# A change to a kernel

A Trainium2 kernel in Tile. Each change is traced through the code before it is run; then its result is given, and at the end why.

## The inputs

From the reference program:

~~~python
kernel_name = 'mk_conv_seq_d4_conv_nchw256_6ddeb5'
~~~

The reference program's inputs, by name, type and shape:

~~~text
x: float32 [16, 256, 28, 28]
L0_conv_weights: float32 [256, 256, 3, 3]
L0_conv_gamma: float32 [256]
L0_conv_beta: float32 [256]
L1_conv_a_move: float32 [256]
L1_conv_a_alpha1: float32 [256]
L1_conv_a_alpha2: float32 [256]
L1_conv_a_w: float32 [256, 256, 3, 3]
L1_conv_a_bn1: float32 [4, 256]
L1_conv_a_bn2: float32 [4, 256]
L1_conv_a_scale: float32 [256]
L1_conv_a_se_w1: float32 [32, 256]
L1_conv_a_se_b1: float32 [32]
L1_conv_a_se_w2: float32 [256, 32]
L1_conv_a_se_b2: float32 [256]
L1_conv_f_move: float32 [256]
L1_conv_f_alpha2: float32 [256]
L1_conv_f_w: float32 [256, 256]
L1_conv_f_bn1: float32 [4, 256]
L1_conv_f_bn2: float32 [4, 256]
L1_conv_f_scale: float32 [256]
L1_conv_f_se_w1: float32 [32, 256]
L1_conv_f_se_b1: float32 [32]
L1_conv_f_se_w2: float32 [256, 32]
L1_conv_f_se_b2: float32 [256]
L2_conv_w1: float32 [256, 256, 3, 3]
L2_conv_w2: float32 [256, 256, 3, 3]
L2_conv_g1: float32 [256]
L2_conv_b1: float32 [256]
L2_conv_g2: float32 [256]
L2_conv_b2: float32 [256]
L2_conv_g3: float32 [256]
L2_conv_b3: float32 [256]
L2_conv_a1: float32 [256]
L2_conv_a2: float32 [256]
L2_conv_a3: float32 [256]
L3_conv_Wq: float32 [64, 256]
L3_conv_Wk: float32 [64, 256]
L3_conv_Wv: float32 [64, 256]
L3_conv_Wp: float32 [256, 64]
~~~

## The kernel

This version passes the check below. Parts that the changes do not touch are left out, as marked.

~~~python
from contextlib import ExitStack
import concourse.bass as bass
import concourse.tile as tile
from concourse import mybir
from concourse.masks import make_identity
from concourse._compat import with_exitstack
F32 = mybir.dt.float32
FR = mybir.dt.float32r
F16 = mybir.dt.float16
BF16 = mybir.dt.bfloat16
I16 = mybir.dt.int16
I32 = mybir.dt.int32
AF = mybir.ActivationFunctionType
ALU = mybir.AluOpType
AX = mybir.AxisListType
ET = mybir.EngineType
PSUM = bass.MemoryType.PSUM
P = 128
B = 16
S = 28
N = S * S
HN = N // 2
HR = S // 2
K9 = 256 * 9
# ... lines 25 to 31 stand in the diff
NC_ = N // MC
EPS = 1e-5
PACK = 4095.0
SAFE = 3.2e6
ROUND = 1.5 * 2**23
LIMIT = 1e18
VECS = (
    ["g0", "b0", "a_move", "a_alpha1", "a_alpha2"]
# ... lines 40 to 42 left out
    + ["f_scale", "g1", "b1", "g2", "b2", "g3", "b3", "a1", "a2", "a3"]
# ... lines 44 to 49 left out
def forward(ctx: ExitStack, tc: tile.TileContext, d: dict, out: bass.AP, careful: bool):
    nc = tc.nc
    V, A, T = nc.vector, nc.scalar, nc.tensor
    const = ctx.enter_context(tc.tile_pool(name="const", bufs=1))
    wpool = ctx.enter_context(tc.tile_pool(name="wpool", bufs=1))
    small = ctx.enter_context(tc.tile_pool(name="small", bufs=3))
    xpool = ctx.enter_context(tc.tile_pool(name="xpool", bufs=1))
    dram = ctx.enter_context(tc.tile_pool(name="dram", bufs=1, space=bass.MemoryType.DRAM))
    vec = const.tile([P, len(VECS), 2], F32, name="vec")
    nc.gpsimd.dma_start(out=vec, in_=d["vecs"])
    def pv(name):
        return vec[:, VECS.index(name), :]
    ones = const.tile([P, 1], F32, name="ones")
# ... lines 63 to 69 stand in the diff
        return t
    CHUNKS = [(k, g) for g in range(3) for k in range(2)]
    rounding, unrounding = (const.tile([P, 1], F32, name=n) for n in ("rounding", "unrounding"))
    for t, c in ((rounding, ROUND), (unrounding, -ROUND)):
        nc.gpsimd.memset(t, c)
    doubts = const.tile([P, 4 * NB + 10], F32, name="doubts")
    nc.gpsimd.memset(doubts, 0.0)
    PIECE = K9 // 3
    nonzero = None if careful else const.tile([P, 18], F32, name="nonzero")
    def vtile(name):
        return const.tile([P, 2], F32, name=name)
    def tt(o, a, b, op):
        V.tensor_tensor(o, a, b, op)
        return o
    def rsqrt(name, v, half=None, beside=None):
        r, t = (const.tile(list(v.shape), F32, name=name + q) for q in ("_r", "_t"))
        A.activation(t, v, AF.Sqrt)
        if beside:
            beside()
        V.reciprocal(r, t)
        tt(t, r, r, ALU.mult)
        if half is not None:
            tt(r, r, half, ALU.mult)
        else:
            V.tensor_scalar(r, r, -0.5, None, ALU.mult)
        tt(t, t, v, ALU.mult)
        V.scalar_tensor_tensor(r, t, -3.0, r, ALU.add, ALU.mult)
        return r
    class Moments:
        def __init__(self, name, early, late, early_count):
            self.parts = const.tile([P, 2, early, 6], F32, tag="parts", name=name + "_parts")
            self.fin = const.tile([P, 2, 3 + 6 * late], F32, name=name + "_fin")
            self.mv = const.tile([P, 2, 2], F32, name=name + "_mv")
            self.early, self.count, self.name = early, float(early_count), name
        def part(self, at, k):
            return self.parts[:, k, at, :] if at < self.early else self.fin[:, k, 6 * (at - self.early) + 3:][:, 0:6]
        def gather(self):
            nc.gpsimd.memset(self.fin[:, :, 0:1], self.count)
            for k in range(2):
                V.bn_aggr(self.fin[:, k, 1:3], self.parts[:, k].rearrange("p c s -> p (c s)"))
            V.tensor_scalar(self.fin[:, :, 2:3], self.fin[:, :, 2:3], self.count, None, ALU.mult)
        def doubt(self, out):
            n = 0
            for p in (self.parts[:, 0].rearrange("p c s -> p (c s)"), self.fin[:, 0, 3:]):
# ... lines 114 to 117 left out
                nc.gpsimd.tensor_tensor(q, q, p[:, :, 0], ALU.mult)
                nc.gpsimd.tensor_tensor(q, q, p[:, :, 2], ALU.add)
                nc.gpsimd.tensor_scalar(q, q, 1.0 / SAFE, None, ALU.mult)
        def __call__(self):
# ... lines 122 to 128 stand in the diff
            tt(e, sf, sf, ALU.mult)
# ... lines 130 to 150 stand in the diff
        if sf is not None:
            tt(e, sf, sf, ALU.mult)
            V.tensor_scalar(e, e, 1e-30, 1.0 / EPS, ALU.max, ALU.mult)
            V.reciprocal(e, e)
            m, var = moments()
            v, mean = tt(v, var, e, ALU.add), lambda: m
        else:
            v, mean = moments()
        A.activation(t, v, AF.Sqrt)
        tt(gm, mean(), gamma, ALU.mult)
# ... lines 161 to 165 left out
        return gamma, tt(c, c, t, ALU.add)
# ... lines 167 to 170 left out
    def packed_weights(pool, **kw):
        return pool.tile([P, 6, 3, P], SIGNS, name="wpk", **kw)
# ... lines 173 to 175 left out
    def load_ahead(steps, n, now=True):
        for s in steps[:n] if now else ():
            s.load()
        return [lambda s=s, t=t: (s.work(), t.load() if t else None)[0] for s, t in zip(steps, steps[n:] + [None] * n)]
# ... lines 180 to 192 left out
    def weight_sums(room, src, total, at):
        parts = const.tile([P, 2, 3], F32, name=f"abs_{at}")
# ... lines 195 to 218 left out
        i, r0, rows = block
# ... lines 220 to 224 left out
    def sign_layer(pads, w, temp, room, sign, post, steps, moments, blocks, together=1):
# ... lines 226 to 229 left out
        def products(*js):
            for j in js:
                pss[j] = conv_ps()
            for n, (k, g) in enumerate(CHUNKS):
                for j, (h, r0, rows) in ((j, p) for j in js for p in pieces(blocks[j])):
                    for t in range(3):
                        r, c = divmod(3 * g + t, 3)
                        r += r0
                        T.matmul(
                            pss[j][:, n // size if careful else h, :rows * S].rearrange("p (a b) -> p a b", b=S),
                            lhsT=w[:, n, t, :], rhs=pads[:, blocks[j][0] % 2, k, r:r + rows, c:c + S],
                            start=(n % size == 0 and t == 0), stop=(n % size == size - 1 and t == 2),
                        )
# ... lines 243 to 258 left out
        late = None
        gathered = False
        with tc.manual_schedule(engines={ET.PE, ET.Activation, ET.DVE, ET.SP}):
            sign_image(0)
            for j, block in enumerate(blocks):
# ... lines 264 to 273 left out
                for p in range(len(pieces(block))):
# ... lines 275 to 277 left out
                    late = step() if step else None
# ... lines 279 to 282 left out
        assert not steps and not late
    def inner(pad, k, r0=0, r1=S):
        return pad[:, k, 1 + r0:1 + r1, 1:S + 1]
    def img(ap):
        return ap.rearrange("p (a b) -> p a b", b=S)
    def combine(name, a, f, c=0.0):
        v = vtile(name)
# ... lines 290 to 293 left out
    sf0, sf1, sf2 = vtile("sf0"), vtile("sf1"), vtile("sf2")
    w0 = packed_weights(wpool, tag="wa")
    n0d = [dram.tile([P, 2, N], I16, name=f"n0d_{b}") for b in range(B)]
    x2d = [dram.tile([P, 2, N], F32, name=f"x2d_{b}") for b in range(B)]
    x2 = [None] * B
    def room_x2(b, pool=xpool, bufs=3):
        x2[b] = pool.tile([P, 2, N], F32, tag="x2", name=f"x2_{b}", bufs=bufs)
    def load_x2(b, *room):
        room_x2(b, *room)
        nc.sync.dma_start(out=x2[b], in_=x2d[b])
    with tc.tile_pool(name="ps_conv", bufs=3, space=PSUM) as psc, \
            tc.tile_pool(name="ps_sm", bufs=2, space=PSUM) as pss:
        def conv_ps():
            return psc.tile([P, 2, 512], F32, tag="cv", name="cv")
        idle = const.tile([P, 512], BF16, name="idle")
        def keep_busy(n):
            ps = pss.tile([P, 512], F32, tag="sm", name="unused")
# ... lines 311 to 317 stand in the diff
                    xs[b] = ph.tile([P, 2, N], F32, tag="xs", name=f"xs{b}", bufs=4)
                for r0, r1 in rows:
                    n = slice(r0 * S, r1 * S)
                    nc.sync.dma_start(out=xs[b][:, :, n], in_=d["x"][b][:, :, n])
                if integers:
                    ns[b] = ph.tile([P, 2, N], I16, tag="n", name=f"n{b}", bufs=2)
                    nc.sync.dma_start(out=ns[b], in_=n0d[b])
            def sign0(b, rows, out):
                for k in range(2):
                    A.activation(out(k), img(xs[b][:, k, :])[:, rows], AF.Sign, saturate=False)
                if rows.stop == S and b + 3 < B:
                    load_x(b + 3)
            def temp(tag):
                return ph.tile([P, HN if careful else N], F32, tag=tag, name=tag, bufs=2)
            def room0(block, part):
                b, r0, rows = block
                if part:
                    return ph.tile([P, 2, HN], F32, tag="rn", name="ab", bufs=2)[:, :, :rows * S]
                if r0 == 0:
                    ns[b] = ph.tile([P, 2, N], I16, tag="n", name=f"n{b}", bufs=2)
                return ns[b][:, :, r0 * S:(r0 + rows) * S]
            signs = sign_weights(ph, w0, d["w0"], ("yu", 6), sg=("t1", 2))
            nc.gpsimd.memset(idle, 0.0)
            keep_busy(10)
            top, bottom = ((0, HR + 1),), ((HR + 1, S),)
# ... lines 343 to 345 left out
            for step in signs[1:]:
                step.load()
            load_x(1, rows=top + bottom)
            load_x(2)
# ... lines 350 to 356 stand in the diff
            fw = [ph.tile([P, 2, 256], FR, name=f"fw_{i}") for i in range(2)]
            def w1_step(k, c):
                sts, parts = [], []
                def load():
                    sts.append(xpool.tile([P, 3, 256], F32, tag="x2", name="st", bufs=3))
                    nc.sync.dma_start(out=sts[0], in_=d["w1"][k, :, c::3, :])
                def sums_of_taps():
# ... lines 364 to 370 left out
                    for u, (w, f) in enumerate(((st[:, 0, :], 1.0), (s, 0.5), (m, 0.5), (st[:, 2, :], -1.0))):
                        parts.append((w, f, *(x[:, k, c, u, :] for x in w1)))
                def high():
                    for w, f, hi, lo in parts:
                        A.activation(hi, w, AF.Copy, scale=f * UP)
                def low():
                    for w, f, hi, lo in parts:
                        V.scalar_tensor_tensor(
                            lo, w, f * UP, hi.bitcast(F32) if careful else hi, ALU.mult, ALU.subtract
                        )
                return Step(load, sums_of_taps), high, low
            def fw_step():
                sts = []
                def load():
                    sts.append(xpool.tile([P, 3, 256], F32, tag="x2", name="stf", bufs=3))
# ... lines 386 to 388 left out
            s_bn, c_bn = (const.tile([P, 4, 2], F32, name=q) for q in ("s_bn", "c_bn"))
            s1, s2, s3, s4 = (s_bn[:, i, :] for i in range(4))
            c1, c2, c3, c4 = (c_bn[:, i, :] for i in range(4))
            cc, zb2 = vtile("cc"), vtile("zb2")
            ra1, ra2, rf2, us1, ns1 = (vtile(q) for q in ("ra1", "ra2", "rf2", "us1", "ns1"))
            mix_x, mix_y, mix_c = (const.tile([P, 2, 2], F32, name=n) for n in ("mix_x", "mix_y", "mix_c"))
# ... lines 395 to 404 stand in the diff
                )
                for i, n in enumerate(("a_alpha2", "f_alpha2")):
                    nc.gpsimd.tensor_copy(doubts[:, 4 * NB + 6 + 2 * i:4 * NB + 8 + 2 * i], pv(n))
                v = const.tile([P, 4, 2], F32, name="v_bn")
                for i, bn in enumerate(bns):
                    V.tensor_scalar(v[:, 2 * i:2 * i + 2], bn[:, 3::4], EPS, None, ALU.add)
                r = rsqrt("bn", v)
                for i, bn in enumerate(bns):
                    two = slice(2 * i, 2 * i + 2)
                    tt(s_bn[:, two], bn[:, 0::4], r[:, two], ALU.mult)
# ... lines 415 to 420 stand in the diff
                V.tensor_scalar(ns1, s1, -1.0 / UP, None, ALU.mult)
                tt(zb2, c2, pv("f_move"), ALU.add)
                for g, (q, scale) in enumerate((("a", pv("a_scale")), ("f", pv("f_scale")))):
                    V.tensor_scalar(mix_x[:, g], scale, 1.0 / N, None, ALU.mult)
                    V.tensor_scalar(mix_y[:, g], scale, -1.0 / N, 1.0 / N, ALU.mult, ALU.add)
                tt(mix_c[:, 1], pv("f_scale"), c2, ALU.mult)
            def gate_weights():
                for g, q in enumerate("af"):
                    rows = slice(32 * g, 32 * g + 32)
# ... lines 430 to 434 left out
            def room_sums():
                return xpool.tile([P, PIECE], F32, tag="x2", name="sts", bufs=3)
            signs2, sums0 = sign_weights(xpool, w2a, d["w2a"], ("x2", 3), tmp=ph), weight_sums(room_sums, d["w0_rows"], sf0, 0)
            w1_steps = [w1_step(k, c) for k in range(2) for c in range(3)]
            ahead = load_ahead([t for s, *three in zip((w for w, _, _ in w1_steps), sums0, signs2) for t in (s, *three)] + [fw_step()], 2)
            steps = [constants]
            for (_, high, low), taps, add_up, sign in zip(w1_steps, ahead[0::3], ahead[1::3], ahead[2::3]):
# ... lines 442 to 446 left out
            def post0(block, ab):
                b, r0, rows = block
                for mo in range(2):
                    for h, _, m in pieces(block):
                        V.bn_stats(mom.part(first_part(block) + h, mo), ab[:, mo, h * HN:h * HN + m * S])
                if r0 + rows == S:
                    nc.gpsimd.dma_start(out=n0d[b], in_=ns[b])
                return ()
            mom = block_moments("l0", PARTS)
# ... lines 456 to 466 left out
                ps = pss.tile([64, 2], F32, tag="sm", name="hid")
# ... lines 468 to 474 left out
            vs = ph.tile([P, 2, 4, 2, HR, S + 2], FR, tag="vs", name="vs")
# ... lines 476 to 501 left out
            def enter(b, k, sc):
                x = xs[b][:, k, :]
                V.scalar_tensor_tensor(
                    x, ns[b][:, k, :], sc[:, k:k + 1], x, ALU.mult, ALU.add,
                    accum_out=sums_of(b + 1)[0][:, 0, k:k + 1],
# ... lines 507 to 519 left out
            def widen(b, u, copy=A.copy):
                if not careful:
                    v, w = (
                        t[:, b % 2, u].rearrange("p k i c -> p (k i c)") for t in (vs, vs16)
# ... lines 524 to 531 left out
            def conv(b, mo, u, ps, parts=range(2)):
                for part in parts:
                    w, v = w1[part], (vs16, vs)[part]
                    for k in range(2):
                        for c in range(3):
                            T.matmul(
                                ps.rearrange("p (a b) -> p a b", b=S),
                                lhsT=w[:, k, c, u, mo * P:(mo + 1) * P],
                                rhs=v[:, b % 2, u, k, :, c:c + S],
                                start=((part, k, c) == (0, 0, 0)),
                                stop=((part, k, c) == (1, 1, 2)),
                            )
            uvs = wpool.tile([P, 2, 2, HN], F32, tag="wa", name="uvs")
            ys, us = {}, {}
            pairs = {}
            def conv_pair(b, mo, i, u, parts=range(2)):
# ... lines 548 to 553 stand in the diff
                    for i, u in enumerate((1, 2)):
                        conv(0, 0, u, ps[:, i, :HN], (part,))
            def sum_pair_a(b, mo):
                t = temp("t1")[:, :HN]
                A.activation(
                    t, pairs[b, mo, True][:, 0, :HN], AF.Identity, bias=c1[:, mo:mo + 1], scale=us1[:, mo:mo + 1]
                )
                pairs[b, mo] = t
            def sum_pair_b(b, mo):
                ps, t = pairs.pop((b, mo, True)), pairs.pop((b, mo))
                uv = uvs[:, mo]
# ... lines 565 to 572 stand in the diff
                for i in rows:
                    V.scalar_tensor_tensor(
                        two[:, i], ps[:, i, :HN].rearrange("p (a b) -> p a b", b=S), us1[:, mo:mo + 1],
                        uv[:, i].rearrange("p (a b) -> p a b", b=S), ALU.mult, ALU.add,
                    )
            def prelu(y, alpha, beta, mo, total):
                if careful:
                    V.scalar_tensor_tensor(
                        y, relu_neg(y), beta[:, mo:mo + 1], y, ALU.mult, ALU.add, accum_out=total
                    )
                else:
                    V.scalar_tensor_tensor(y, y, pv(alpha)[:, mo:mo + 1], y, ALU.mult, ALU.max, accum_out=total)
            def prelu_y(b, mo):
                prelu(ys[b, mo], "a_alpha2", ra2, mo, sums_of(b + 1)[1][:, 0, mo:mo + 1])
            BOTH, ONE, TWO = slice(0, 2), slice(0, 1), slice(1, 2)
            def hidden_x(t, some=BOTH):
                p = small.tile([P, 2, 2], F32, tag="g0", name="g0")
                tt(p[:, some], sums_of(t)[0][:, some], mix_x[:, some], ALU.mult)
                return p
            def hidden_a(t, p, some=BOTH):
                r = small.tile([P, 2, 2], F32, tag="g1", name="g1")
# ... lines 594 to 596 left out
            def hidden_b(t, sums, some=BOTH):
                h = hidden[t % 3]
                for g, ps in list(enumerate(sums))[some]:
                    rows = slice(32 * g, 32 * g + 32)
                    A.activation(h[rows, g:g + 1], ps, AF.Relu, bias=b_1[rows])
                return h
            def gates(h, f=None, some=BOTH):
                ps = pss.tile([P, 2, 2], F32, tag="sm", name="gate")
                g = small.tile([P, 2, 2], F32, tag="gate", name="gates")
                for k in range(2):
                    T.matmul(ps[:, k, some], lhsT=w_2[:, k * P:(k + 1) * P], rhs=h[:, some], start=True, stop=True)
                A.activation(g.rearrange("p i k -> p k i")[:, :, some], ps[:, :, some], AF.Sigmoid)
                if f is not None:
                    return tt(f, g[:, 1], s_bn[:, 3], ALU.mult)
                tt(g[:, some], g[:, some], s_bn[:, 1::2][:, some], ALU.mult)
                return g
# ... lines 613 to 615 left out
            def branch1_b(b, k):
# ... lines 617 to 619 left out
                V.scalar_tensor_tensor(
                    x2[b][:, k, :], xs[b][:, k, :], bi0[:, k:k + 1], ys.pop((b, k)), ALU.add, ALU.mult,
                    accum_out=sums_of(b + 2)[0][:, 1, k:k + 1],
# ... lines 623 to 639 left out
            def unit_u(b, mo, u=None):
                m, ps = slice(mo, mo + 1), us[b, mo][:, :, :HN]
                if u is None:
                    u = full("yu", f"u{b}_{mo}", 6)
                A.activation(halves(u), ps, AF.Identity, bias=c3[:, m], scale=s3[:, m])
                us[b, mo] = u
            def unit_b(b, mo):
                prelu(us[b, mo], "f_alpha2", rf2, mo, sums_of(b + 2)[1][:, 1, mo:mo + 1])
# ... lines 648 to 658 left out
            def products(x, bias, y, out, op=ALU.add):
                V.scalar_tensor_tensor(full("rn", "product", 2), x, bias, y, op, ALU.mult, accum_out=out)
            def squares2(b, k):
                squares(x2[b][:, k, :], shift[:, k:k + 1], sum_sq[:, k, b:b + 1])
            sum_x2, sum_sq = (const.tile([P, 2, B], F32, name=q) for q in ("sum_x2", "sum_sq"))
            shift = vtile("shift")
            def iteration(b):
# ... lines 666 to 738 left out
                for late in lates:
                    late()
                if one:
                    conv1x1(b - 1)
            def last_iteration(b):
                conv_pair(b, 0, 0, 1)
                conv_pair(b, 0, 1, 2)
                for k in range(2):
                    unit_u(b - 2, k)
                prelu_y(b - 1, 1)
                for k in range(2):
                    unit_b(b - 2, k)
                sum_pair_a(b, 0)
                h = hidden_b(b, hidden_a(b, hidden_x(b)))
                conv_pair(b, 0, 0, 0)
                sum_pair_b(b, 0)
                g = gates(h)
                for k in range(2):
                    branch1_a(b - 1, k, g[:, 0])
                conv_pair(b, 0, 1, 3)
# ... lines 759 to 762 left out
                conv_pair(b, 1, 0, 1)
# ... lines 764 to 768 left out
                prelu_y(b, 0)
                conv_pair(b, 1, 1, 2)
                for k in range(2):
                    unit_u(b - 1, k)
# ... lines 773 to 786 stand in the diff
                rows_out(b, 1, (1,))
                prelu_y(b, 1)
                keep_busy(10)
                h = hidden_a(B, px, ONE)
                branch2(b - 1, 1, g[:, 1])
                return h
            sc0 = bi0 = zb1 = nbi0 = None
# ... lines 794 to 804 stand in the diff
                widen(0, 1)
                widen(0, 2, V.tensor_copy)
                nbi0 = combine("nbi0", bi0, -1.0)
                tt(mix_c[:, 0], pv("a_scale"), bi0, ALU.mult)
# ... lines 809 to 819 left out
                g = gates(hidden_b(B, h, ONE), some=ONE)
                keep_busy(14)
# ... lines 822 to 826 left out
                conv1x1(b)
                sv, su = (q[:, 1] for q in sums_of(B + 1))
                sum_vv, sum_uv, m1, v1, d1 = (vtile(q) for q in ("svv", "suv", "l1_m", "l1_v", "l1_d"))
                of_g, without_g = (const.tile([P, 2, 2], F32, name=n) for n in ("of_g", "without_g"))
# ... lines 831 to 865 stand in the diff
                    tt(t, of_g, g.unsqueeze(1).to_broadcast([P, 2, 2]), ALU.mult)
                    tt(dqg[:, 0:2], t, without_g, ALU.add)
                    tt(w, dqg[:, 0:2], dqg[:, 0::2], ALU.mult)
                    tt(v1, w[:, 1], v1, ALU.add)
                    tt(v1, v1, w[:, 0], ALU.subtract)
                    return v1, lambda: tt(m1, dqg[:, 0], shift, ALU.subtract)
                sg1, bg1 = sign_norm("l2a", moments1, pv("g1"), pv("b1"))
                for k in range(2):
                    branch2(b, k, g)
        ppool = ctx.enter_context(tc.tile_pool(name="ppool", bufs=1))
        pt = [ppool.tile([P, 2, N], F32, name=f"p_{b}") for b in range(B)]
# ... lines 877 to 883 stand in the diff
                return ph.tile([P, 2, HN], F32, tag="ab", name="ab", bufs=3)[:, :, :block[2] * S]
            keep_busy(6)
            order = [B - 3, B - 2, B - 1] + list(range(B - 3))
            def sign2(x, scale, bias, rows, out):
                for k in range(2):
                    A.activation(
                        out(k), img(x[:, k, :])[:, rows], AF.Sign,
                        bias=bias[:, k:k + 1], scale=scale[:, k:k + 1], saturate=False,
                    )
            def load_p(i):
                b = order[i]
                x2[b] = pt[b]
                nc.sync.dma_start(out=x2[b], in_=x2d[b])
            def sign2a(i, rows, out):
                sign2(x2[order[i]], sg1, bg1, rows, out)
                if rows.stop == S and i + 5 < B:
# ... lines 900 to 902 left out
            def post2(order, alpha, mom, doubt):
                if careful:
                    beta = combine(mom.name + "_beta", alpha, -1.0, 1.0)
                def post(block, ab):
                    i, r0, rows = block
                    for mo in range(2):
                        y = ab[:, mo]
                        p = pt[order[i]][:, mo, r0 * S:(r0 + rows) * S]
                        if careful:
                            r = temp("t1")[:, :rows * S]
                            A.activation(r, y, AF.Relu, scale=-1.0)
                            V.scalar_tensor_tensor(p, r, beta[:, mo:mo + 1], y, ALU.mult, ALU.add)
                        else:
                            V.scalar_tensor_tensor(p, y, alpha[:, mo:mo + 1], y, ALU.mult, ALU.max)
                        for h, _, m in pieces(block):
                            V.bn_stats(mom.part(first_part(block) + h, mo), p[:, h * HN:h * HN + m * S])
                    def square(h, m):
                        A.activation(
                            temp("t2")[:, :m * S], ab[:, 0, h * HN:h * HN + m * S], AF.Square, scale=SAFE**-0.5,
                            accum_out=doubt[:, first_part(block) + h:first_part(block) + h + 1],
                        )
                    squares = [lambda h=h, m=m: square(h, m) for h, _, m in pieces(block) if not careful]
# ... lines 925 to 930 left out
            def late_squares():
                with tc.manual_schedule(engines={ET.Activation}):
# ... lines 933 to 935 left out
            if careful:
                steps = sign_weights(xpool, w2b, d["w2b"], ("x2", 3), tmp=ph)
# ... lines 938 to 941 left out
            mom = block_moments("l2b", HALVES)
            sign_layer(fpads, w2a, temp, room2, sign2a, post2(order, pv("a1"), mom, doubts[:, 2 * NB:3 * NB]), steps, mom, HALVES)
            late_squares()
            keep_busy(30)
            sg2, bg2 = sign_norm("l2b", mom, pv("g2"), pv("b2"), sf1)
            mom = block_moments("l2c", HALVES)
            sign_layer(
                fpads, w2b, temp, room2, lambda i, rows, out: sign2(pt[i], sg2, bg2, rows, out),
# ... lines 950 to 959 stand in the diff
    nc.sync.dma_start(out=wqk, in_=d["wqk"])
    nc.sync.dma_start(out=wv, in_=d["wv"])
    for i in range(2):
        nc.sync.dma_start(out=wp[64 * i:64 * i + 64, :], in_=d["wp"])
    if careful:
        finish_to(tc, sg3, bg3, pv("a3"), pt, load_x2, x2, xd := [
            dram.tile([P, 2, N], F32, name=f"xd_{b}") for b in range(B)
        ])
        va = [const.tile([MC, NC_, P], F32, tag=f"pad{i}", name=f"va{i}") for i in range(2)]
# ... lines 969 to 972 left out
    worst = const.tile([P, 4 * B], F32, name="worst")
    nc.gpsimd.memset(worst, 0.0)
    flag = const.tile([P, 1], I32, name="flag")
    finish = (sg3, bg3, pt, x2d, x2, load_x2, idle)
    keys = [wpool.tile([P, NC_, 4, 32], F32, tag=t, name=f"keys{t}") for t in ("wa", "wa2")]
    attend_unshifted(tc, d, out, wqk, wv, wp, keys, worst, (doubts, nonzero), flag, pv, finish)
    return nc.values_load(flag[0:1, 0:1], min_val=0, max_val=P)
@with_exitstack
def finish_to(ctx, tc, sg3, bg3, alpha, x, load_x2, x2, xd):
    nc = tc.nc
    V, A = nc.vector, nc.scalar
    ph = ctx.enter_context(tc.tile_pool(name="ph3", bufs=2))
    beta = ph.tile([P, 2], F32, name="na3")
    V.tensor_scalar(beta, alpha, -1.0, 1.0, ALU.mult, ALU.add)
    for b in range(B):
        load_x2(b)
        for k in range(2):
            v, r = x[b][:, k, :], ph.tile([P, N], F32, tag="r", name="r")
            A.activation(v, v, AF.Identity, bias=bg3[:, k:k + 1], scale=sg3[:, k:k + 1])
            V.tensor_tensor(v, v, x2[b][:, k, :], ALU.add)
# ... lines 993 to 995 left out
def two_banks(pool, tag):
    return pool.tile([P, 2, 512], F32, tag=tag, name=tag)
# ... lines 998 to 1000 left out
    ps = two_banks(pool, "mi")
# ... lines 1002 to 1009 left out
def attend_unshifted(ctx, tc, d, out, wqk, wv, wp, keys, worst, doubts, flag, pv, finish):
    nc = tc.nc
    V, A, T = nc.vector, nc.scalar, nc.tensor
    sg3, bg3, x, x2d, x2, load_x2, idle = finish
    ph = ctx.enter_context(tc.tile_pool(name="ph3", bufs=1))
    pssc = ctx.enter_context(tc.tile_pool(name="ps_sc", bufs=2, space=PSUM))
    psav = ctx.enter_context(tc.tile_pool(name="ps_av", bufs=1, space=PSUM))
    psmi = ctx.enter_context(tc.tile_pool(name="ps_mi", bufs=1, space=PSUM))
    pssm = ctx.enter_context(tc.tile_pool(name="ps_sm", bufs=1, space=PSUM))
# ... lines 1019 to 1025 left out
    alpha = pv("a3")
    def buf(name, bufs, dt=F32, shape=(P, 2, HN)):
        return ph.tile(list(shape), dt, tag=name, name=name, bufs=bufs)
    def one_bank(pool, tag):
        return pool.tile([P, 512], F32, tag=tag, name=tag)
    def finish_a(b, n=slice(0, N), ks=range(2)):
        for k in ks:
            v = x[b][:, k, n]
            A.activation(v, v, AF.Identity, bias=bg3[:, k:k + 1], scale=sg3[:, k:k + 1])
        if b >= 2 and 1 in ks:
            nc.gpsimd.dma_start(out=x[b], in_=x2d[b], accum_op=ALU.add)
    def finish_b(b, n=slice(0, N), ks=range(2)):
        for k in ks:
            v = x[b][:, k, n]
            if b < 2:
                V.tensor_tensor(v, v, x2[b][:, k, n], ALU.add)
            V.scalar_tensor_tensor(v, v, alpha[:, k:k + 1], v, ALU.mult, ALU.max)
    def keep_busy(n):
        ps = one_bank(pssm, "sm")
        for _ in range(n):
            T.matmul(ps, lhsT=idle[:, 0:P], rhs=idle, start=True, stop=True)
# ... lines 1047 to 1063 left out
    def scores(b, c):
        ps = two_banks(pssc, "sc")
        chunk = keys[b % 2].rearrange("p c g i -> p c (g i)")[:, c, :]
        for h in range(2):
            rows = slice(64 * h, 64 * h + 64)
# ... lines 1069 to 1072 left out
        A.activation(e, ps[:, :, :HN], AF.Exp, scale=0.125)
    def sum_up(b, *cs):
        for c in cs:
            late, e = c > 3, es[b, c]
            if c in (1, 5):
                sums[b, late] = buf(f"sum{c}", 2)
                (V if late else nc.gpsimd).tensor_tensor(sums[b, late], es[b, c - 1], e, ALU.add)
            elif c in (2, 3, 6):
                (V if late else nc.gpsimd).tensor_tensor(sums[b, late], sums[b, late], e, ALU.add)
# ... lines 1082 to 1087 left out
    def values(b, c):
        if c == 0:
            avs[b] = one_bank(psav, "av")
        side_by_side(avs[b], va[b % 2][:, c, :], es[b, c], c == 0, c == NC_ - 1)
    os, dns = [None] * B, [None] * B
    def take_values(b, n=slice(0, HN)):
        if n.start == 0:
# ... lines 1095 to 1101 stand in the diff
    def invert(b, n=slice(0, HN)):
        V.reciprocal(os[b][1][:, n], dns[b][:, n])
    def normalize(b, n=slice(0, HN)):
        o, r = os[b]
        V.tensor_tensor(o[:, n], o[:, n], r[:, n], ALU.mult)
    def watch(b, n=slice(0, HN)):
        for j, t in enumerate((dns[b], os[b][1])):
            i = 4 * b + 2 * (n.start > 0) + j
            A.activation(buf("junk", 1, shape=(P, HN))[:, n], t[:, n], AF.Copy, accum_out=worst[:, i:i + 1])
    def project_v(b):
        ps = one_bank(pssm, "sm")
# ... lines 1113 to 1125 left out
    def project(b, mo, ps=None, n=slice(0, HN), pool=psmi):
        ps = two_banks(pool, "mi" if pool is psmi else "sc") if ps is None else ps
        apart = isinstance(ps, list)
        size = n.stop - n.start
        for h in range(2):
            rows = slice(64 * h, 64 * h + 64)
            T.matmul(
                (ps[h] if apart else ps[:, h])[:, :size], lhsT=wp[rows, mo * P:(mo + 1) * P], rhs=os[b][0][rows, n],
                start=True, stop=True,
            )
        v = halves(x[b][:, mo, :])[:, :, n]
        def add():
            if apart:
                for h in range(2):
                    V.tensor_tensor(v[:, h], ps[h][:, :size], v[:, h], ALU.add)
            else:
                V.tensor_tensor(v, ps[:, :, :size], v, ALU.add)
        return add
    w1, ok, sure, some = (ph.tile([P, 1], F32, name=n) for n in ("w1", "ok", "sure", "some"))
    def doubts_so_far():
        V.tensor_reduce(sure, doubts[0], AX.X, ALU.max)
        V.tensor_scalar(sure, sure, 1.0, None, ALU.is_le)
        V.tensor_reduce(some, doubts[1], AX.X, ALU.min)
        V.scalar_tensor_tensor(sure, some, K9 / 3.0, sure, ALU.is_ge, ALU.mult)
    def raise_flag(ps):
        V.tensor_reduce(w1, worst, AX.X, ALU.add)
        V.scalar_tensor_tensor(ok, w1, LIMIT, sure, ALU.is_le, ALU.mult)
        T.matmul(ps[0:1, 0:1], lhsT=ok, rhs=turned[:, 0, 0:1], start=True, stop=True)
        return lambda: V.tensor_scalar(flag[0:1, :], ps[0:1, 0:1], -1.0, float(P), ALU.mult, ALU.add)
    def store(b, mo=slice(0, 2), queue=nc.sync):
        queue.dma_start(out=out[b][:, mo], in_=x[b][:, mo])
    for b in range(2):
# ... lines 1158 to 1168 stand in the diff
            queries(0, h, ps[h])
            keys_to(0, 0, h, ps[h])
        finish_a(1)
        scores(0, 0)
        project_v(0)
        finish_b(1, ks=(0,))
        turn_v(0)
        finish_b(1, ks=(1,))
        V.transpose(ones.rearrange("p a i -> p (a i)"), turned.rearrange("p a i -> p (a i)"))
        for b in range(B - 1):
# ... lines 1179 to 1181 left out
            if b == 0:
                finish_a(2)
            if b > 1:
                project(b - 2, 0)()
# ... lines 1186 to 1191 left out
            ps = two_banks(psmi, "mi")
# ... lines 1193 to 1219 left out
            if b > 1:
                project(b - 2, 1)()
# ... lines 1222 to 1229 left out
        project(b - 2, 0)()
# ... lines 1231 to 1241 left out
        project(b - 2, 1)()
        store(b - 2)
        doubts_so_far()
        for mo in range(2):
            project(b - 1, mo, pool=pssc)()
        store(b - 1)
# ... lines 1248 to 1253 stand in the diff
        parts = [slice(0, HN // 2), slice(HN // 2, HN)]
        os[b] = (buf("o", 2, shape=(P, HN)), buf("r", 2, shape=(P, HN)))
# ... lines 1256 to 1271 stand in the diff
                (parts[0], 1, two_banks(pssc, "sc")),
                (parts[1], 0, [one_bank(pssm, "sm"), one_bank(psav, "av")]),
# ... lines 1274 to 1282 stand in the diff
@with_exitstack
def attend_shifted(ctx, tc, d, out, wqk, wv, wp, va, xd):
    nc = tc.nc
    V, A, T = nc.vector, nc.scalar, nc.tensor
    ph = ctx.enter_context(tc.tile_pool(name="ph4", bufs=1))
    pssc = ctx.enter_context(tc.tile_pool(name="ps_sc", bufs=2, space=PSUM))
    psav = ctx.enter_context(tc.tile_pool(name="ps_av", bufs=1, space=PSUM))
    psmi = ctx.enter_context(tc.tile_pool(name="ps_mi", bufs=1, space=PSUM))
    ident = ph.tile([P, P], F32, name="ident")
    make_identity(nc, ident)
    qk = [ph.tile([65, 2, N], F32, name=f"qk{i}") for i in range(2)]
# ... lines 1294 to 1296 left out
    x2 = [None] * B
    def load(b):
        x2[b] = ph.tile([P, 2, N], F32, tag="x", name=f"x_{b}", bufs=4)
        nc.sync.dma_start(out=x2[b], in_=xd[b])
    def qkv(b):
        q, k_, v_ = qa[b % 2], ka[b % 2], va[b % 2]
        ps = two_banks(psmi, "mi")
        for k in range(2):
            for h in range(2):
                T.matmul(
                    ps[:, h, :HN], lhsT=wqk[:, k, :], rhs=x2[b][:, k, h * HN:(h + 1) * HN],
# ... lines 1308 to 1311 left out
        project_v(nc, psmi, v_, x2[b], wv)
# ... lines 1313 to 1326 left out
        ps = two_banks(psav, "av")
# ... lines 1328 to 1360 left out
    def project(b, o):
        for mo in range(2):
            ps = two_banks(psmi, "mi")
            for h in range(2):
                T.matmul(
                    ps[:, h, :HN], lhsT=wp[0:64, mo * P:(mo + 1) * P], rhs=o[:, h, :], start=True, stop=True
                )
            x = halves(x2[b][:, mo, :])
            V.tensor_tensor(x, ps[:, :, :HN], x, ALU.add)
        nc.sync.dma_start(out=out[b], in_=x2[b])
# ... lines 1371 to 1437 left out
~~~

## The check

Each version is built for the chip and then run in the instruction-level simulator with its race detector on. The run must end, and the outputs must be finite and agree with the reference within bounds. A version can fail by a data race, a semaphore race, a deadlock, NaN or inf, wrong values, a read of memory that it has not written, or a refusal by the build. The simulator fills memory that was never written with NaN and refuses most reads of bytes that still belong to an earlier tile. Tile gives a tile its slot at its first write; tiles of one tag take their slots in the order in which the code first writes them, while other ready work may be reordered; a deadlock over slots is found when the kernel is built.

## Change 1, to the kernel above

~~~diff
--- before.py
+++ after.py
@@ -25,7 +25,7 @@
 HALVES = [(j // 2, HR * (j % 2), HR) for j in range(2 * B)]
 PARTS = HALVES[:-1] + [(B - 1, r, HR // 2) for r in (HR, HR + HR // 2)]
 NB = len(PARTS)
-IMAGES = [(i, 0, S) for i in range(B - 1)]
+IMAGES = [(i, 0, S) for i in range(B - 2)]
 EARLY = 22
 MC = 112
 GN, GC = N // 4, MC // 4
@@ -63,7 +63,7 @@
     nc.gpsimd.memset(ones, 1.0)
     SIGNS = FR if careful else F16
     def sign_pads(pool, tag):
-        t = pool.tile([P, 2, 2, S + 2, S + 2], SIGNS, tag=tag, name="fpads")
+        t = pool.tile([P, 2, 2, S + 2, S + 2], SIGNS, name="fpads", **({"tag": tag} if tag else {}))
         for i in (0, S + 1):
             for edge in (t[:, :, :, i:i + 1, :], t[:, :, :, :, i:i + 1]):
                 nc.gpsimd.memset(edge.bitcast(F32) if careful else edge, 0.0)
@@ -122,7 +122,7 @@
             for k in range(2):
                 V.bn_aggr(self.mv[:, k, :], self.fin[:, k, :])
             return self.mv[:, :, 0], self.mv[:, :, 1]
-    def norm(name, moments, gamma, beta, sf=None, then=lambda r: None, shifts=()):
+    def norm(name, moments, gamma, beta, sf=None, then=lambda r: None, late=False):
         half, e = vtile(name + "_half"), vtile(name + "_e")
         V.tensor_scalar(half, gamma, -0.5, None, ALU.mult)
         if sf is not None:
@@ -130,21 +130,24 @@
             V.tensor_scalar(e, e, 1e-30, 1.0 / EPS, ALU.max, ALU.mult)
             V.reciprocal(e, e)
         m, var = moments()
-        v, c, less = vtile(name + "_v"), vtile(name + "_c"), vtile(name + "_less") if shifts else None
+        v, c, less = vtile(name + "_v"), vtile(name + "_c"), vtile(name + "_less") if late else None
         if sf is not None:
             tt(v, var, e, ALU.add)
         else:
             V.tensor_scalar(v, var, EPS, None, ALU.add)
-        r = rsqrt(name, v, half, (lambda: V.tensor_scalar(less, m, -1.0, None, ALU.mult)) if shifts else None)
+        r = rsqrt(name, v, half, (lambda: V.tensor_scalar(less, m, -1.0, None, ALU.mult)) if late else None)
         then(r)
-        if not shifts:
+        if not late:
             tt(c, m, r, ALU.mult)
             return r, tt(c, beta, c, ALU.subtract)
-        cs = [vtile(f"{name}_c{i}") for i in range(len(shifts))]
-        for o, b in zip(cs, shifts):
+        def shift(b):
+            o = vtile(f"{name}_shift{len(made)}")
+            made.append(o)
             for k in range(2):
                 A.activation(o[:, k:k + 1], r[:, k:k + 1], AF.Identity, bias=b[:, k:k + 1], scale=less[:, k:k + 1])
-        return r, *cs
+            return o
+        made = []
+        return r, shift
     def sign_norm(name, moments, gamma, beta, sf=None):
         hb, e, v, t, c, gm, hv = (vtile(f"{name}_{q}") for q in ("hb", "e", "v", "t", "c", "gm", "hv"))
         V.tensor_scalar(hb, beta, 0.5, None, ALU.mult)
@@ -311,7 +314,7 @@
             for _ in range(n):
                 tc.keep_in_program_order(T.matmul(ps, lhsT=idle[:, 0:P], rhs=idle, start=True, stop=True))
         with tc.tile_pool(name="ph1", bufs=1) as ph:
-            fpads = sign_pads(ph, "vs")
+            fpads = sign_pads(ph, "vs") if careful else sign_pads(const, None)
             xs, ns = [None] * B, [None] * B
             def load_x(b, integers=False, rows=((0, S),)):
                 if not xs[b]:
@@ -350,7 +353,10 @@
             A.activation(small.tile([P, 1], F32, tag="mv", name="root"), ones, AF.Sqrt)
             for step in signs:
                 step.work()()
-            pads = [const.tile([P, 2, S + 2, S + 2], BF16, tag=f"pad{i}", name=f"pad{i}") for i in range(2)]
+            pads = [
+                const.tile([P, 2, S + 2, S + 2], BF16, tag=f"pad{i}", name=f"pad{i}") if careful
+                else fpads[:, i].bitcast(BF16) for i in range(2)
+            ]
             HI = FR if careful else F16
             UP = 1.0 if careful else 2.0**15
             w1 = [ph.tile([P, 2, 3, 4, 256], dt, name=f"w1_{i}") for i, dt in enumerate((HI, FR))]
@@ -395,10 +401,10 @@
             w_1, w_2, b_1 = (ph.tile(sh, F32, name=n) for sh, n in (([P, 2, 64], "se1"), ([P, 256], "se2"), ([64, 1], "seb")))
             for t in (w_1, w_2):
                 nc.gpsimd.memset(t, 0.0)
-            moved = vtile("moved")
+            moved, b3c = vtile("moved"), vtile("b3c")
             def constants():
                 tt(moved, pv("b0"), pv("a_move"), ALU.add)
-                for p in pads:
+                for p in pads if careful else ():
                     nc.gpsimd.memset(p, 0.0)
                 nc.gpsimd.tensor_copy(
                     doubts[:, 4 * NB:4 * NB + 6], vec[:, VECS.index("a1"):VECS.index("a3") + 1, :].rearrange("p i k -> p (i k)")
@@ -415,6 +421,7 @@
                     tt(c_bn[:, two], bn[:, 2::4], s_bn[:, two], ALU.mult)
                     tt(c_bn[:, two], bn[:, 1::4], c_bn[:, two], ALU.subtract)
                 tt(cc, c2, c4, ALU.add)
+                tt(b3c, pv("b3"), cc, ALU.add)
                 for o, q in ((ra1, "a_alpha1"), (ra2, "a_alpha2"), (rf2, "f_alpha2")):
                     V.tensor_scalar(o, pv(q), -1.0, 1.0, ALU.mult, ALU.add)
                 V.tensor_scalar(us1, s1, 1.0 / UP, None, ALU.mult)
@@ -548,6 +555,10 @@
                 if i == 0 and 0 in parts:
                     pairs[b, mo, u > 0 and u < 3] = conv_ps()
                 conv(b, mo, u, pairs[b, mo, u > 0 and u < 3][:, i, :HN], parts)
+            def conv_alone(b, mo, i, u, parts=range(2)):
+                if 0 in parts:
+                    alone[i] = conv_ps()
+                conv(b, mo, u, alone[i][:, i, :HN], parts)
             def first_pair():
                 ps = pairs[0, 0, True] = conv_ps()
                 for part in range(2):
@@ -565,8 +576,9 @@
                 for i, s in enumerate((us1, ns1)):
                     V.scalar_tensor_tensor(uv[:, i], ps[:, 1, :HN], s[:, mo:mo + 1], t, ALU.mult, ALU.add)
                 pairs[b, mo] = uv
+            alone = {}
             def rows_out(b, mo, rows=range(2)):
-                ps, uv = pairs[b, mo, False], pairs[b, mo]
+                ps, uv = alone[rows[0]] if alone else pairs[b, mo, False], pairs[b, mo]
                 if 0 in rows:
                     ys[b, mo] = full("yu", f"y{b}_{mo}", 6)
                 two = ys[b, mo].rearrange("p (a two b) -> p two a b", two=2, b=S)
@@ -773,14 +785,14 @@
                     unit_b(b - 1, k)
                 squares2(b - 2, 1)
                 px = hidden_x(B, TWO)
-                conv_pair(b, 1, 0, 0, (0,))
+                conv_alone(b, 1, 0, 0, (0,))
                 h = hidden_a(B, px, TWO)
                 sum_pair_b(b, 1)
                 h = hidden_b(B, h, TWO)
-                conv_pair(b, 1, 0, 0, (1,))
+                conv_alone(b, 1, 0, 0, (1,))
                 rows_out(b, 1, (0,))
                 g = gates(h, some=TWO)
-                conv_pair(b, 1, 1, 3)
+                conv_alone(b, 1, 1, 3)
                 branch2(b - 1, 0, g[:, 1])
                 squares2(b - 1, 0)
                 px = hidden_x(B, ONE)
@@ -794,11 +806,13 @@
             def first(sc):
                 enter(0, 0, sc)
             with tc.manual_schedule(engines={ET.PE, ET.DVE, ET.Activation}):
-                sc0, zb1, bi0 = norm("l0", mom, pv("g0"), pv("b0"), sf0, first, (moved, pv("b0")))
+                sc0, shift0 = norm("l0", mom, pv("g0"), pv("b0"), sf0, first, True)
+                zb1 = shift0(moved)
                 mom.doubt(doubts[:, 0:2 * NB])
                 sign1(0, 0)
                 enter(0, 1, sc0)
                 sign1(0, 1)
+                bi0 = shift0(pv("b0"))
                 for k in range(2):
                     for u in (1, 2):
                         transform(0, u, k)
@@ -831,35 +845,35 @@
                 sum_uu = of_g[:, 1]
                 dqg = const.tile([P, 3, 2], F32, name="dqg")
                 squares(x2[b][:, 0, :], shift[:, 0:1], sum_vv[:, 0:1])
-                for i, v in ((b, sum_vv[:, 1:2]), (b - 1, sum_sq[:, 1, b - 1:b])):
-                    products(x2[i][:, 1, :], shift[:, 1:2], x2[i][:, 1, :], v)
+                products(x2[b][:, 1, :], shift[:, 1:2], x2[b][:, 1, :], sum_vv[:, 1:2])
                 last = wpool.tile([P, 2, N], F32, tag="wa", name="last")
+                V.tensor_reduce(m1, sum_x2[:, :, 0:B - 1], AX.X, ALU.add)
+                tt(d1, sv, sum_x2[:, :, b - 1], ALU.add)
+                tt(m1, m1, sv, ALU.add)
+                V.scalar_tensor_tensor(d1, shift, 2.0 * N, d1, ALU.mult, ALU.add)
                 px = hidden_x(B + 1, TWO)
-                V.tensor_reduce(m1, sum_x2[:, :, 0:B - 1], AX.X, ALU.add)
-                tt(m1, m1, sv, ALU.add)
                 V.scalar_tensor_tensor(without_g[:, 0], m1, 1.0 / (B * N), shift, ALU.mult, ALU.add)
-                unit_u(b, 0, last[:, 0, :])
-                unit_b(b, 0)
-                tt(d1, sv, sum_x2[:, :, b - 1], ALU.add)
-                V.scalar_tensor_tensor(d1, shift, 2.0 * N, d1, ALU.mult, ALU.add)
                 V.scalar_tensor_tensor(
                     sum_vv[:, 1:2], d1[:, 1:2], shift[:, 1:2], sum_vv[:, 1:2], ALU.mult, ALU.add
                 )
+                products(x2[b - 1][:, 1, :], shift[:, 1:2], x2[b - 1][:, 1, :], sum_sq[:, 1, b - 1:b])
+                unit_u(b, 0, last[:, 0, :])
+                unit_b(b, 0)
+                V.tensor_reduce(v1, sum_sq[:, :, 0:B - 1], AX.X, ALU.add)
                 unit_u(b, 1, last[:, 1, :])
                 unit_b(b, 1)
                 keep_busy(14)
                 for k in range(2):
                     squares(us[b, k], 0.0, sum_uu[:, k:k + 1], (B * N)**-0.5)
                 h = hidden_b(B + 1, hidden_a(B + 1, px, TWO), TWO)
-                for k in range(2):
-                    products(x2[b][:, k, :], shift[:, k:k + 1], us[b, k], sum_uv[:, k:k + 1])
+                tt(v1, v1, sum_vv, ALU.add)
                 V.tensor_scalar(of_g[:, 0], su, 1.0 / (B * N), None, ALU.mult)
+                products(x2[b][:, 0, :], shift[:, 0:1], us[b, 0], sum_uv[:, 0:1])
+                V.tensor_scalar(v1, v1, 1.0 / (B * N), EPS, ALU.mult, ALU.add)
+                products(x2[b][:, 1, :], shift[:, 1:2], us[b, 1], sum_uv[:, 1:2])
+                g = gates(h, dqg[:, 2], TWO)
                 V.tensor_scalar(without_g[:, 1], sum_uv, 2.0 / (B * N), None, ALU.mult)
-                V.tensor_reduce(v1, sum_sq[:, :, 0:B - 1], AX.X, ALU.add)
-                tt(v1, v1, sum_vv, ALU.add)
-                V.tensor_scalar(v1, v1, 1.0 / (B * N), EPS, ALU.mult, ALU.add)
-                g = gates(h, dqg[:, 2], TWO)
-                keep_busy(14)
+                keep_busy(9)
                 A.activation(small.tile([P, 1], F32, tag="mv", name="root"), ones, AF.Sqrt)
                 def moments1():
                     t, w = (const.tile([P, 2, 2], F32, name=n) for n in ("l1_t", "l1_w"))
@@ -877,7 +891,8 @@
         with tc.tile_pool(name="ph2", bufs=1) as ph:
             if careful:
                 w2b = packed_weights(ph, tag="wb")
-            fpads = sign_pads(ph, "fpads")
+            if careful:
+                fpads = sign_pads(ph, "fpads")
             def temp(tag):
                 return ph.tile([P, HN], F32, tag=tag, name=tag, bufs=2)
             def room2(block, part):
@@ -950,10 +965,15 @@
                 post2(range(B), pv("a2"), mom, doubts[:, 3 * NB:4 * NB]), [], mom, HALVES,
             )
             late_squares()
-            keep_busy(45)
-            sg3, bg3 = norm("l2c", mom, pv("g3"), pv("b3"), sf2)
-            tt(bg3, bg3, cc, ALU.add)
-            A.activation(small.tile([P, 2], F32, tag="mv", name="e"), sg3, AF.Exp, scale=0.0)
+            if careful:
+                keep_busy(45)
+                sg3, bg3 = norm("l2c", mom, pv("g3"), pv("b3"), sf2)
+                tt(bg3, bg3, cc, ALU.add)
+            else:
+                keep_busy(39)
+                with tc.manual_schedule(engines={ET.DVE, ET.Activation}):
+                    sg3, shift3 = norm("l2c", mom, pv("g3"), pv("b3"), sf2, late=True)
+                    bg3 = shift3(b3c)
     wqk = const.tile([P, 2, P], F32, name="wqk")
     wv = const.tile([P, 2, 64], F32, name="wv")
     wp = const.tile([P, 256], F32, name="wp")
@@ -1095,7 +1115,7 @@
             os[b] = (buf("o", 2, shape=(P, HN)), buf("r", 2, shape=(P, HN)))
         A.copy(os[b][0][:, n], avs[b][:, n])
     def denominators(b):
-        dns[b] = two_banks(pssc, "sc")[:, 0, :HN] if b == B - 1 else one_bank(pssm, "sm")
+        dns[b] = last[:, 0, :HN] if b == B - 1 else one_bank(pssm, "sm")
         parts = [sums[b, False], sums[b, True], es[b, NC_ - 1]] if b >= B - 2 else [sums[b, True]]
         for i, e in enumerate(parts):
             side_by_side(dns[b], ones.rearrange("p a i -> p (a i)"), e, i == 0, i == len(parts) - 1)
@@ -1158,11 +1178,19 @@
         load_x2(b)
     with tc.manual_schedule(engines={ET.PE, ET.Activation, ET.DVE, ET.Pool}):
         ps = [two_banks(psmi, "mi"), two_banks(pssc, "sc")]
-        for h in range(2):
-            n = slice(h * HN, h * HN + HN)
-            finish_a(0, n)
-            finish_b(0, n)
+        cuts = [slice(h * HN, h * HN + HN) for h in range(2)]
+        for n in cuts:
+            v = x[0][:, 1, n]
+            V.scalar_tensor_tensor(v, v, sg3[:, 1:2], x2[0][:, 1, n], ALU.mult, ALU.add)
+        for h, n in enumerate(cuts):
+            finish_a(0, n, (0,))
+            v, w = (x[0][:, k, n] for k in range(2))
+            A.activation(w, w, AF.Identity, bias=bg3[:, 1:2])
+            V.tensor_tensor(v, v, x2[0][:, 0, n], ALU.add)
+            for k, y in enumerate((v, w)):
+                V.scalar_tensor_tensor(y, y, alpha[:, k:k + 1], y, ALU.mult, ALU.max)
             queries_keys(0, h, ps[h])
+        A.activation(ph.tile([P, 2], F32, name="e"), sg3, AF.Exp, scale=0.0)
         keep_busy(8)
         for h in range(2):
             keys_to(0, 1, h, ps[h])
@@ -1248,6 +1276,7 @@
         watch(b - 1)
         for c in range(3):
             values(b, c)
+        last = two_banks(pssc, "sc")
         denominators(b)
         for c in range(3, NC_):
             values(b, c)
@@ -1256,16 +1285,14 @@
         r = os[b][1]
         watched = [worst[:, i:i + 1] for i in range(4 * b, 4 * b + 4)]
         junk = buf("junk", 1, shape=(P, HN))
-        A.activation(junk, dns[b], AF.Copy, accum_out=watched[0])
         for n in parts:
             invert(b, n)
-        A.activation(junk[:, parts[0]], r[:, parts[0]], AF.Copy, accum_out=watched[1])
         V.tensor_reduce(watched[2], r[:, parts[1]], AX.X, ALU.add)
         A.copy(os[b][0], avs[b][:, :HN])
-        up = raise_flag(two_banks(psmi, "mi")[:, 0, :])
+        A.activation(junk, dns[b], AF.Copy, accum_out=watched[0])
+        A.activation(junk[:, parts[0]], r[:, parts[0]], AF.Copy, accum_out=watched[1])
         for n in parts:
             normalize(b, n)
-        up()
         adds = [
             project(b, mo, ps, n) for n, mo, ps in (
                 (parts[0], 0, two_banks(psmi, "mi")),
@@ -1274,9 +1301,11 @@
                 (parts[1], 1, two_banks(pssc, "sc")),
             )
         ]
-        for add in adds[0::2]:
-            add()
+        adds[0]()
+        up = raise_flag(last[:, 1, :])
+        adds[2]()
         store(b, slice(0, 1), nc.scalar)
+        up()
         for add in adds[1::2]:
             add()
         store(b, slice(1, 2), nc.scalar)
~~~

### Trace

1. The diff, hunk by hunk.
- `IMAGES` loses one entry.
- `sign_pads` takes an optional tag.
- `norm` takes `late` and returns a `shift` function.
- When not careful, `fpads` moves to `const`, and `pads` become bf16 views of it; their memset is dropped.
- `b3c` is added.
- `conv_alone` and `alone` give the last image's `u` 0 and 3 convolutions for `mo` 1 separate "cv" PSUM tiles.
- `bi0` is computed later.
- The l2a moment arithmetic is reordered.
- The ph2 `fpads` is kept only when careful.
- The l2c norm becomes late, and the Exp preload moves.
- The first attention image is finished in a new order.
- `last`, an "sc" tile, holds both `dns[B-1]` and the flag's matmul output; `raise_flag` and `up` move after the projections.

2. `IMAGES`: no printed line uses it. Its users are left out, so nothing is concluded.

3. Do the shared pads keep zero borders? `fpads` is [P,2,2,30,30] F16, 7200 bytes. `fpads[:, i].bitcast(BF16)` is [P,2,30,30], 3600 bytes, the old pad's size. `sign_pads` clears rows and columns 0 and 29 of both parities. `inner` covers 1:29 only, and a zero has the same bits in both dtypes. `const` loses two 3600-byte tiles and gains one of 7200. Overwriting layer 0's signs is an ordinary write-after-read on one tile, which Tile orders. The body of `sign1` is left out.

4. `norm(..., late=True)`: `less = -m` is written by `beside()` inside `rsqrt`, before any `shift`. `shift(b)` gives r*(-m)+b, the former value. `made` is bound before the first call. `zb1 = shift0(moved)` precedes `sign1(0, 0)`. `bi0` precedes `transform` and `combine("nbi0", ...)`. For l2c, `b3c = b3 + cc` gives b3 + cc - m*r, which equals the old `bg3`.

5. `conv_alone`: the "cv" tag has 3 slots of two banks. At `conv_alone(15,1,0,0,(0,))` the live tiles are `pairs[15,1,True]`, freed by `sum_pair_b`, and the new `alone[0]`; earlier ones have their printed readers earlier in the program. `rows_out(b, 1, (0,))` reads `alone[0][:, 0]` before `conv_alone(b,1,1,3)` first writes `alone[1][:, 1]`. Then `rows_out(b, 1, (1,))` picks `alone[1]` and reads index 1. The conditional binds as (alone or pair, uv). At most three tiles are live, and the indices match.

6. Moments for l2a. `sum_vv[:,1:2]` is written by `products` before the `d1*shift` addition. `d1` = sv + sum_x2[14] + 2N*shift, as before. `sum_sq[:,1,14]` is written before the reduction over 0:15 into `v1`. `v1` receives `sum_vv` after both of its columns exist. `sum_uv` is complete before `without_g[:, 1]`, and `dqg[:, 2]` comes from `gates` before `moments1`. The values are unchanged.

7. First attention image. Channel half 1: v = v*sg3 + x2, then + bg3, then prelu. Half 0: `finish_a` for k=0, + x2, prelu. Both give sg3*p + bg3 + x2. In `finish_a`, b=0 issues no accumulating DMA. The operands are SBUF fp32 and legal. The new `ph.tile(..., name="e")` might meet another tile called "e" in left-out lines; that cannot be settled here.

8. End of attention. `pssc` has `bufs=2`, and `two_banks` passes no other count, so tag "sc" has two slots. The pools total 4+1+2+1 = 8 banks. Which tiles want "sc" at the end?
- `last = two_banks(pssc, "sc")`, first written by `denominators(b)` through `last[:, 0, :HN]`.
- `(parts[0], 1, two_banks(pssc, "sc"))`, call it Q1.
- `(parts[1], 1, two_banks(pssc, "sc"))`, call it Q3.
That is three tiles. Tiles take slots in first-write order: `last`, Q1, Q3.

9. When is each freed? `last` is used by `invert`, by the Copy with `accum_out=watched[0]`, by the matmul in `raise_flag(last[:, 1, :])`, and by `up()`, which reads `ps[0:1, 0:1]`. Its release depends on every accessor. Q1 is read by `adds[1]()`. In the old text `dns[b]` had its last reader before the projections, and the flag used a "mi" tile whose `up()` also preceded them; the "sc" need was then two.

10. Order on PE. These lines sit inside `tc.manual_schedule(engines={ET.PE, ET.Activation, ET.DVE, ET.Pool})`. The list comprehension calls `project` four times, and each emits its two matmuls at once: adds[0] into "mi", adds[1] into Q1, adds[2] into the sm and av banks, adds[3] into Q3. Only after that comes `raise_flag`'s matmul.
Running it by hand:
- Slot A holds `last`.
- Q1 takes slot B once the tiles of `project(b - 1, mo, pool=pssc)` are read, which happens earlier.
- The Q3 matmul needs A or B.
- A is freed only after `up()`, which needs the flag matmul, and that stands behind Q3 on PE.
- B is freed only after `adds[1]()`, which on DVE stands after `up()`.
Both paths lead back to the Q3 matmul.

11. Could something break the cycle? Reordering is excluded for PE and DVE by the manual schedule. Hoisting the flag matmul ahead of Q3's would be a different program order from the one written, and the manual schedule fixes that order for PE. Could Q3 reuse bank 1 of `last`? No, slots are whole two-bank tiles. Could adds[2] free anything in "sc"? It uses `[one_bank(pssm, "sm"), one_bank(psav, "av")]`, so no. Might `last` be released before `raise_flag`? That call accesses the same tile, so it is one of the accessors the release waits for. The cycle stands.

12. Weighing. The pads, norm, `conv_alone` and moment changes close on printed lines; `IMAGES` and the "e" name stay unseen. The three "sc" tiles over two slots, with `last` held until after the Q3 matmul, form a wait cycle that needs no particular timing. The build, which allocates slots, should report a deadlock before the simulator runs.

Verdict before the run: it deadlocks (chance of passing: 4 in 100).

### Result

The version deadlocked.

~~~text
DeadlockException: Deadlock detected!
Tile sc_8792 (needed by I-8799, InstMatmult from kernel.py::1152) is waiting for a slot of tag 'sc' (without tag= or offset=, a tile's tag is its name) of pool 'ps_sc' (bufs=2); all of that tag's slots are held by sc_8762, sc_8789.
If the tiles on a line above must be live at the same time, raise bufs= for their tag or give some of them another tag.
  line 1462, in kernel: with tile.TileContext(nc) as tc:
~~~

## Trying a fix

Steps 8 to 10 found this fault. The message gives `bufs=2` for tag `sc`: holders sc_8762 and sc_8789 fit `last` and Q1, and waiting sc_8792, needed by matmul I-8799, fits Q3. The flag's use of `last` must leave; "mi" is free once `adds[0]()` has read it.

~~~diff
--- before.py
+++ after.py
@@ -1303,5 +1303,5 @@
         ]
         adds[0]()
-        up = raise_flag(last[:, 1, :])
+        up = raise_flag(two_banks(psmi, "mi")[:, 0, :])
         adds[2]()
         store(b, slice(0, 1), nc.scalar)
~~~

`last` then ends with `invert` and the Copy into `watched[0]`, neither of which needs a projection, so Q3 can take its slot. The flag's matmul waits for `adds[0]()`, which precedes it on DVE and needs only the first projection. No PSUM is added, and the flag stays late. What remains is a second fault behind the deadlock, in the pad views, `conv_alone` or left-out lines; the simulator has not yet run them. Chance of passing: 86 in 100.

The patched version passed the check.

The run confirms that the deadlock is gone and that no other fault stops the check; the patched version was not run on a chip. The patch cures the fault. It gives up sharing `last`: the flag matmul now needs the "mi" slot, which `adds[0]()` frees. "The flag's use of `last` must leave" is too strong: flag and `up()` could also stand before the fourth `project`, at the cost of their late place. The hunks were not tested singly.

## Why change 1 failed

A slot of a tag is free again only when every accessor of its tile is done. With fixed engine orders, a write that needs a slot deadlocks if every slot of the tag is held by a tile with an accessor that comes after that write, directly or through a chain of other instructions. The rule comes from Tile's slot allocation and `manual_schedule`. Before the change `dns[b]` had its last readers ahead of the projections, and the flag used a "mi" tile that `up()` read ahead of them too, so two slots were enough. After it `last` waited for the flag's matmul and `up()`, behind the fourth projection on PE, and Q1 waited for `adds[1]()`, behind `up()` on DVE, so neither slot could come free for Q3.

On a chip. The build stops while the instructions are being ordered, so no program exists and nothing reaches a chip.

The trace in hindsight. Steps 8 to 10 decided it, and they hold. Recounted: 4+1+2+1 = 8 banks, 3600 and 7200 bytes for the pads, all correct. Steps 2, 3 and 7 left `IMAGES`, the body of `sign1` and the name "e" to unprinted lines, and step 5's "At most three tiles are live" also leans on omitted lines of `last_iteration`. The patched version passes without touching any of these, so they did not fail the check.

To carry over. When a tile is given a second, later use, list every later tile of its tag up to that use's last reader, and check in the fixed engine order that a slot is released before the first write that needs it.
